# A change to a kernel

A Trainium2 kernel in Tile for eight cores. Each change is traced through the code before it is run; then its result is given, and at the end why.

## The inputs

From the reference program:

~~~python
kernel_name = 'mk_conv_attn_hybrid_d2_conv_nchw256_r4_436eb7'
~~~

The reference program's inputs, by name, type and shape, before any split over the cores:

~~~text
x: bfloat16 [16, 64, 16, 16]
L0_conv_W1: bfloat16 [64, 64]
L0_conv_b1: bfloat16 [64]
L0_conv_Wl: bfloat16 [9, 256, 128]
L0_conv_bl: bfloat16 [9, 128]
L0_conv_Wr: bfloat16 [9, 256, 128]
L0_conv_Wf: bfloat16 [128, 256]
L0_conv_bf: bfloat16 [256]
L0_conv_W2: bfloat16 [64, 64]
L0_conv_b2: bfloat16 [64]
L1_attn_W_in: bfloat16 [64, 256]
L1_attn_b_in: bfloat16 [256]
L1_attn_W_conv: bfloat16 [128, 128]
L1_attn_b_conv: bfloat16 [128]
L1_attn_A_log: bfloat16 [128, 16]
L1_attn_W_bc: bfloat16 [128, 32]
L1_attn_b_bc: bfloat16 [32]
L1_attn_W_dt: bfloat16 [128, 128]
L1_attn_b_dt: bfloat16 [128]
L1_attn_W_out: bfloat16 [128, 64]
L1_attn_b_out: bfloat16 [64]
L1_ffn_Wr: bfloat16 [64, 8]
L1_ffn_br: bfloat16 [8]
L1_ffn_ln_g: bfloat16 [8, 64]
L1_ffn_ln_b: bfloat16 [8, 64]
L1_ffn_W1: bfloat16 [8, 64, 256]
L1_ffn_b1: bfloat16 [8, 256]
L1_ffn_W2: bfloat16 [8, 256, 64]
L1_ffn_b2: bfloat16 [8, 64]
~~~

## The kernel

This version passes the check below. Parts that the changes do not touch are left out, as marked.

~~~python
import contextlib
import ml_dtypes
import numpy as np
import concourse.bass as bass
import concourse.tile as tile
from concourse import mybir
F = mybir.ActivationFunctionType
A = mybir.AluOpType
BF = mybir.dt.bfloat16
F32 = mybir.dt.float32
EDGES = [("A", "B"), ("B", "A"), ("A", "C"), ("C", "A"), ("B", "C"), ("C", "B"), ("A", "A"), ("B", "B"), ("C", "C")]
NODES = {"A": (0, 32), "B": (32, 48), "C": (48, 64)}
# ... lines 13 to 15 left out
def const_tables():
    eye = np.eye(128, dtype=np.float32)
    M = np.zeros((128, 134), np.float32)
    mask = np.zeros((128, 134), np.float32)
    ind9 = np.zeros((128, 128), np.float32)
    for b in range(2):
        M[np.arange(64), 64 * b + np.arange(64)] = 1
        mask[64 * b : 64 * b + 64, 64 * b : 64 * b + 64] = 1
        for ti, t in enumerate(TYPES):
            lo, hi = NODES[t]
            M[lo:hi, 128 + 2 * ti + b] = 1.0 / (hi - lo)
            mask[64 * b : 64 * b + 64, 128 + 2 * ti + b] = 1
            for i, e in enumerate(EDGES):
                if e[1] == t:
                    ind9[i, 64 * b + lo : 64 * b + hi] = 1
    pair = np.kron(np.eye(64), np.full((2, 2), 0.5)).astype(np.float32)
    bd = np.kron(np.eye(2), np.full((64, 64), 1.0 / 64)).astype(np.float32)
    bd0 = np.zeros((128, 128), np.float32)
    bd0[0:64] = 1.0 / 64
    cent = eye - bd
    Ez = np.zeros((128, 248), np.float32)
    Ez[np.arange(128), 120 + np.arange(128) // 16] = 1
    diag8 = np.tile(np.eye(8, dtype=np.float32).reshape(1, 64), (128, 1))
    S = np.zeros((128, 16, 8, 16), np.float32)
    for k in range(128):
        S[k, k // 8, k % 8, :] = 1
    b16 = lambda v: np.ascontiguousarray(v.reshape(128, -1).astype(ml_dtypes.bfloat16))
    raw = lambda v: np.ascontiguousarray(v).view(ml_dtypes.bfloat16)
    t1 = dict(pair=raw(pair), ident=b16(eye), M=b16(M), mask=b16(mask), cent=b16(cent), ind9=b16(ind9))
    t2 = dict(bd=b16(bd), bd0=b16(bd0), Ez=b16(Ez), diag8=b16(diag8))
    t3 = dict(S=b16(S))
    out = []
    for t in (t1, t2, t3):
        pos, cols = {}, 0
        for k, v in t.items():
            pos[k] = (cols, cols + v.shape[1])
            cols += v.shape[1]
        out.append((np.concatenate(list(t.values()), axis=1), pos))
    return out
def kernel(tc, ins, outs):
    nc = tc.nc
    out = outs[0]
    (c1v, c1p), (c2v, c2p), (c3v, c3p) = const_tables()
    with (
        tc.sbuf_pool(name="w", bufs=1) as wp,
        tc.sbuf_pool(name="s", bufs=2) as sp,
        tc.sbuf_pool(name="c", bufs=3) as cp,
        tc.sbuf_pool(name="a", bufs=12) as ap_,
        tc.psum_pool(name="big", bufs=3) as pbig,
        tc.psum_pool(name="mm", bufs=2) as pmm,
        tc.psum_pool(name="y", bufs=3) as py,
    ):
        def mm(dt=F32):
            return pmm.tile([128, 512], dt, name="mm")
        def big():
            return pbig.tile([128, 2, 256], F32, name="big")
        def W(shape, name, dt=BF):
            return wp.tile(shape, dt, name=name)
        ordered = contextlib.ExitStack()
        ordered.enter_context(tc.manual_schedule())
        nc.scalar.preload_act_table_set("natural_log_exp_and_others")
        q = nc.sync
        g = nc.gpsimd
        dup = lambda ap, n: ap.unsqueeze(0).broadcast_to([2, *n])
        half = lambda t: t[:]
        x = W([128, 256], "x")
        q.dma_start(out=x[:], in_=ins["x"][:].rearrange("b c h w -> (b c) (h w)"))
        w1d = W([128, 64], "w1d")
        c1 = W(list(c1v.shape), "c1")
        q.dma_start(out=c1[:], in_=nc.inline_tensor(c1v, "const_table_1")[:])
        q.dma_start(out=w1d[:], in_=dup(ins["L0_conv_W1"][:], [64, 64]))
        w1T = W([64, 129], "w1T")
        g.dma_start(out=w1T[:, 128:129], in_=ins["L0_conv_b1"][:].unsqueeze(1))
        wr = W([128, 9, 2, 128], "wr")
        for t in range(3):
            q.dma_start(out=wr[:, 3 * t : 3 * t + 3], in_=ins["L0_conv_Wr"][3 * t : 3 * t + 3].rearrange("i (p j) h -> p i j h", j=2))
        wl = W([128, 9, 2, 128], "wl")
        for t in range(3):
            q.dma_start(out=wl[:, 3 * t : 3 * t + 3], in_=ins["L0_conv_Wl"][3 * t : 3 * t + 3].rearrange("i (p j) h -> p i j h", j=2))
        wz = W([128, 512], "wz")
        nc.vector.memset(wz[:], 0.0)
        w2bd = W([128, 128], "w2bd")
        nc.vector.memset(w2bd[:], 0.0)
        for b in range(2):
            r = slice(64 * b, 64 * b + 64)
            q.dma_start(out=w2bd[r, r], in_=ins["L0_conv_W2"][:])
        wf = W([128, 256], "wf")
        q.dma_start(out=wf[:], in_=ins["L0_conv_Wf"][:])
        bl = W([9, 128], "bl")
# ... lines 105 to 112 stand in the diff
        nc.vector.memset(epsb[:], 1e-5)
        vec = W([32, 128], "vec")
        nc.vector.memset(vec[:], 0.0)
        wfu = W([128, 2, 128], "wfu")
        nc.gpsimd.memset(wfu[:], 0.0)
        wing = W([128, 2, 128], "wing")
        nc.vector.memset(wing[:], 0.0)
        R = W([128, 2, 72], "R")
        nc.vector.memset(R[:], 0.0)
        win = W([128, 256], "win")
        q.dma_start(out=win[:], in_=dup(ins["L1_attn_W_in"][:], [64, 256]))
        wconv = W([128, 128], "wconv")
        q.dma_start(out=wconv[:], in_=ins["L1_attn_W_conv"][:])
        c2 = W(list(c2v.shape), "c2")
        q.dma_start(out=c2[:], in_=nc.inline_tensor(c2v, "const_table_2")[:])
        wdt = W([128, 128], "wdt")
        q.dma_start(out=wdt[:], in_=ins["L1_attn_W_dt"][:])
        wbc = W([128, 32], "wbc")
        q.dma_start(out=wbc[:], in_=ins["L1_attn_W_bc"][:])
        c3 = W(list(c3v.shape), "c3")
        q.dma_start(out=c3[:], in_=nc.inline_tensor(c3v, "const_table_3")[:])
        w1f = W([64, 8, 256], "w1f")
        q.dma_start(out=w1f[:], in_=ins["L1_ffn_W1"][:].rearrange("e d h -> d e h"))
        wout = W([128, 64], "wout")
        q.dma_start(out=wout[:], in_=ins["L1_attn_W_out"][:])
        wrt = W([64, 8], "wrt")
        q.dma_start(out=wrt[:], in_=ins["L1_ffn_Wr"][:])
        w2f = W([128, 8, 2, 64], "w2f")
        q.dma_start(out=w2f[:], in_=ins["L1_ffn_W2"][:].rearrange("e (p j) d -> p e j d", j=2))
        g.dma_start(out=vec[0:16, :], in_=ins["L1_attn_A_log"][:].rearrange("(g c) n -> g (c n)", c=8))
        g.dma_start(out=vec[16:18, :], in_=ins["L1_attn_b_in"][:].rearrange("(a b) -> a b", a=2))
        g.dma_start(out=vec[18:19, :], in_=ins["L1_attn_b_conv"][:].unsqueeze(0))
        g.dma_start(out=vec[19:20, :], in_=ins["L1_attn_b_dt"][:].unsqueeze(0))
        g.dma_start(
# ... lines 147 to 152 stand in the diff
        b1f = W([8, 256], "b1f")
        g.dma_start(out=b1f[:], in_=ins["L1_ffn_b1"][:])
        woT = W([64, 129], "woT")
        g.dma_start(out=woT[:, 128:129], in_=ins["L1_attn_b_out"][:].unsqueeze(1))
        bo = W([1, 72], "bo")
# ... lines 158 to 165 stand in the diff
        ident, M, mask, cent, ind9 = part1("ident"), part1("M")[0:64, :], part1("mask"), part1("cent"), part1("ind9")
# ... lines 167 to 175 stand in the diff
        pw1 = mm(BF)
        nc.tensor.transpose(pw1[0:64, 0:128], w1d[:], ident)
        nc.scalar.copy(w1T[:, 0:128], pw1[0:64, 0:128])
        mv = W([128, 2], "mv", F32)
        nc.vector.bn_aggr(mv[:], st[:])
        nc.vector.scalar_tensor_tensor(mv[:, 1:2], mv[:, 0:1], mv[:, 0:1], mv[:, 1:2], A.mult, A.add)
        pg = mm()
        nc.tensor.matmul(pg[:, 0:2], pair, mv[:], start=True, stop=True)
        pxc = big()
        pxcv = pxc[:, 0, :]
        nc.tensor.matmul(pxcv, cent, x[:], start=True, stop=False)
        pw1b = big()
        nc.tensor.matmul(pw1b[:, 0, 0:134], w1T[:, 0:128], M, start=True, stop=True)
        po = py.tile([128, 512], F32, name="yp")
        warm(2)
        gm = W([128, 2], "gm", F32)
        nc.vector.tensor_copy(gm[:], pg[:, 0:2])
        gv = W([128, 1], "gv", F32)
        nc.vector.scalar_tensor_tensor(gv[:], gm[:, 0:1], gm[:, 0:1], gm[:, 1:2], A.mult, A.subtract)
        gr = W([128, 1], "gr", F32)
        nc.scalar.activation(gr[:], gv[:], F.Ln, bias=epsb[:], scale=-1.0)
        nc.scalar.activation(gr[:], gr[:], F.Exp, scale=-0.5)
        w1bd = W([128, 134], "w1bd")
        nc.vector.tensor_mul(w1bd[:], pw1b[:, 0, 0:134], mask)
        xn = W([128, 256], "xn")
        nc.vector.tensor_scalar(xn[:], x[:], gm[:, 0:1], gr[:], A.subtract, A.mult)
        warm(1)
        pb1 = big()
        nc.tensor.matmul(pb1[0:1, 0, 0:134], w1T[:, 128:129], M, start=True, stop=True)
        b1row = W([1, 134], "b1row")
        nc.scalar.copy(b1row[:], pb1[0:1, 0, 0:134])
        xv = xn[:].rearrange("p (f j) -> p j f", j=2)
        hf = W([128, 2, 134], "hf")
        phs = []
        for j in range(2):
            ph = mm()
            nc.tensor.matmul(ph[:, 0:134], xv[:, j, :], w1bd[:], start=True, stop=False)
            nc.tensor.matmul(ph[:, 0:134], ones[:, 0:128], b1row[:], start=False, stop=True)
            (nc.vector.tensor_copy if j == 0 else nc.scalar.copy)(hf[:, j, :], ph[:, 0:134])
        warm(1)
        ov = po[:, 0:128].rearrange("p (b n) -> p b n", b=2)
        nc.tensor.matmul(po[:, 0:128], bl[:], ind9[0:9, :], start=True, stop=False)
        for i, (src, dst) in enumerate(EDGES):
            lo, hi = NODES[dst]
            for j in range(2):
                nc.tensor.matmul(
                    ov[:, :, lo:hi], wr[:, i, j, :],
# ... lines 223 to 231 stand in the diff
            m = 128 + 2 * TYPES.index(src)
            for j in range(2):
                nc.tensor.matmul(
                    ov[:, :, lo:hi], wl[:, i, j, :],
# ... lines 236 to 242 stand in the diff
        nc.tensor.transpose(pw2[:, 0:128], w2bd[:], ident)
        w2T = W([128, 128], "w2T")
        nc.vector.tensor_copy(w2T[:], pw2[:, 0:128])
        pT2 = mm(BF)
# ... lines 247 to 281 stand in the diff
        warm(1)
        pvv = big()
        nc.tensor.matmul(pvv[:, 0, :], bd0, sq[:], start=True, stop=True)
        nc.tensor.matmul(pvv[:, 1, :], bd, sq[:], start=True, stop=True)
        pz0 = big()
        nc.tensor.matmul(pz0[:, 0, :], wfu[:, 0, :], xcb[:], start=True, stop=True)
        warm(2)
        lr = W([128, 2, 256], "lr", F32)
        nc.scalar.activation(lr[:, 0, :], pvv[:, 0, :], F.Ln, bias=epsb[:])
        nc.scalar.activation(lr[:, 0, :], lr[:, 0, :], F.Exp, scale=-0.5)
# ... lines 292 to 297 stand in the diff
        u = W([128, 2, 256], "u")
        gate = W([128, 2, 256], "gate")
# ... lines 300 to 307 stand in the diff
        b30 = W([128, 1], "b30", F32)
        def sigmoid(src, nbias, shape, name):
            e = sp.tile(shape, F32, name=name)
            nc.scalar.activation(e[:], src, F.Exp, bias=nbias, scale=-1.0)
            nc.scalar.activation(e[:], e[:], F.Ln, bias=1.0)
            nc.scalar.activation(e[:], e[:], F.Exp, scale=-1.0)
            return e
        def front_a(b):
            if b == 0:
                z = W([128, 256], "z0", F32)
                nc.vector.tensor_mul(z[:], pz0[:, 0, :], lr[:, 0, :])
            else:
                pz = big()
                nc.tensor.matmul(pz[:, 0, :], wfu[:, b, :], xl[:], start=True, stop=True)
                z = pz[:, 0, :]
            e = sigmoid(z[:] if b == 0 else z, bfu[:, 1:2], [128, 256], "sg")
            yield
            nc.vector.scalar_tensor_tensor(xc[:, b, :], z[:] if b == 0 else z, bfu[:, 0:1], e[:], A.add, A.mult)
        def front_b(b):
            pdt, pbc = big(), big()
            nc.tensor.matmul(pdt[:, 0, :], wdt[:], xc[:, b, :], start=True, stop=True)
            for k in range(2):
                nc.tensor.matmul(pbc[:, k, :], wbr[:, k].rearrange("p c n -> p (c n)"), xc[:, b, :], start=True, stop=True)
            e2 = sp.tile([128, 256], F32, name="sp")
            nc.scalar.activation(e2[:], pdt[:, 0, :], F.Exp, bias=vt[:, 19:20])
            nc.scalar.activation(e2[:], e2[:], F.Ln, bias=1.0)
            m30 = sp.tile([128, 256], F32, name="m30")
            if b == 0:
                yield
                nc.vector.tensor_scalar(m30[:], pdt[:, 0, :], vt[:, 19:20], 30.0, A.add, A.max)
                nc.vector.tensor_tensor(dt[:, b, :], e2[:], m30[:], A.min)
                nc.vector.tensor_mul(u[:, b, :], dt[:, b, :], xc[:, b, :])
                nc.vector.memset(dt[:, b, 0:1], 1e30)
                for k in range(2):
                    nc.scalar.activation(bcs[b][k][:], pbc[:, k, :], F.Identity, bias=vt[:, 20 + k : 21 + k])
            else:
                nc.scalar.activation(m30[:], pdt[:, 0, :], F.Relu, bias=b30[:])
                for k in range(2):
                    nc.scalar.activation(bcs[b][k][:], pbc[:, k, :], F.Identity, bias=vt[:, 20 + k : 21 + k])
                yield
                nc.vector.scalar_tensor_tensor(dt[:, b, :], m30[:], 30.0, e2[:], A.add, A.min)
                nc.vector.tensor_mul(u[:, b, :], dt[:, b, :], xc[:, b, :])
                nc.vector.memset(dt[:, b, 0:1], 1e30)
            for gi in range(4 if b == 0 else 0, 16):
                nc.sync.dma_start(out=uss[b][:, gi, :], in_=u[8 * gi : 8 * gi + 8, b, :].unsqueeze(1).broadcast_to([8, 16, 256]))
        def gates_a():
            pgt = big()
            for b in range(2):
                nc.tensor.matmul(pgt[:, b, :], wing[:, b, :], xl[:], start=True, stop=True)
            e = sigmoid(pgt[:], nvt[:, 17:18], [128, 2, 256], "sgg")
            yield
            nc.vector.scalar_tensor_tensor(gate[:], pgt[:], vt[:, 17:18], e[:], A.add, A.mult)
        def gates_b():
            pt = mm()
            nc.tensor.matmul(pt[:, 0:256], ident, x[:], start=True, stop=False)
            nc.tensor.matmul(pt[:, 0:256], ident, b2bc, start=False, stop=False)
            nc.tensor.matmul(pt[:, 0:256], w2bd[:], of[:], start=False, stop=True)
            nc.scalar.copy(tch[:], pt[:, 0:256])
# ... lines 366 to 372 stand in the diff
        def prep_w1(es):
            for e in es:
                if e < 5:
                    nc.vector.tensor_scalar(w1a[0:64, e, :], w1f[:, e, :], lgbT[:, e : e + 1], None, A.mult)
                else:
                    nc.scalar.activation(w1a[0:64, e, :], w1f[:, e, :], F.Copy, scale=lgbT[:, e : e + 1])
        def prep_b():
            zb = W([64, 8, 8], "zb")
            nc.gpsimd.tensor_mul(zb[:], diag8[0:64, :].rearrange("p (e k) -> p e k", e=8), lgbT[:, 8:16].unsqueeze(2).broadcast_to([64, 8, 8]))
            pr = mm()
            c64 = cent[0:64, 0:64]
            nc.tensor.matmul(pr[0:64, 0:8], c64, wrt[:], start=True, stop=True)
            nc.tensor.matmul(pr[64:128, 0:8], c64, wrt[:], start=True, stop=True)
            nc.tensor.matmul(pr[:, 8:16], ones[:, 0:128], brr[:], start=True, stop=True)
            pwT = mm(BF)
            nc.tensor.transpose(pwT[0:64, 0:128], wout[:], ident)
            nc.scalar.copy(R[0:64, 0, 64:72], pr[0:64, 0:8])
            nc.scalar.copy(R[64:128, 1, 64:72], pr[64:128, 0:8])
            nc.scalar.copy(brb[:], pr[:, 8:16])
            nc.scalar.copy(woT[:, 0:128], pwT[0:64, 0:128])
            yield
            pbb = mm()
            nc.tensor.matmul(pbb[0:8, 0:256], ident[0:8, 0:8], b1f[:], start=True, stop=False)
            for e in range(8):
                nc.tensor.matmul(pbb[0:8, 0:256], zb[:, e, :], w1f[:, e, :], start=False, stop=(e == 7))
            b1e = W([8, 256], "b1e")
            nc.scalar.copy(b1e[:], pbb[0:8, 0:256])
            nc.sync.dma_start(out=w1a[64:65, :, :], in_=b1e[:])
            yield
            pwo = mm()
            nc.tensor.matmul(pwo[:, 0:8], woT[:, 0:128], R[0:64, 0, 64:72], start=True, stop=True)
            nc.tensor.matmul(pwo[0:1, 8:16], woT[:, 128:129], R[0:64, 0, 64:72], start=True, stop=True)
# ... lines 405 to 418 stand in the diff
        def decay(s):
            b, c = divmod(s, 8)
            pa = big()
            for k in (0, 1, 0, 1) if s > 1 else (0, 1):
                nc.tensor.matmul(pa[:, k, :], S[:, 2 * c + k, :], dt[:, b, :], start=True, stop=True)
            a = ap_.tile([128, 2, 256], F32, name="a")
            for k in range(2):
                nc.scalar.activation(a[:, k, :], pa[:, k, :], F.Exp, scale=aneg[:, 2 * c + k : 2 * c + k + 1])
            a_[s] = a
        def drive(s):
            b, c = divmod(s, 8)
            bb = cp.tile([128, 2, 256], BF, name="bb", bufs=4)
            brep = bcs[b][0][:].unsqueeze(1).broadcast_to([128, 2, 256])
            if s < 2:
                pu = mm()[:].rearrange("p (k t) -> p k t", k=2)
                for k in range(2):
                    nc.tensor.matmul(pu[:, k, :], S[:, 2 * c + k, :], u[:, b, :], start=True, stop=True)
                nc.vector.tensor_mul(bb[:], pu, brep)
            else:
                eng = nc.gpsimd if s in POOL_BB else nc.vector
                eng.tensor_mul(bb[:], uss[b][:, 2 * c : 2 * c + 2, :], brep)
            bb_[s] = bb
        hs = {}
        def scan(s):
            h = cp.tile([128, 2, 256], BF, name="h")
            nc.vector.tensor_tensor_scan(fl(h), fl(a_.pop(s)), fl(bb_.pop(s)), 0.0, A.mult, A.add)
            hs[s] = h
        hcs = {}
        def read(s):
            b, c = divmod(s, 8)
            hc = cp.tile([128, 2, 256], BF, name="hc")
            eng = nc.vector if s == 15 else nc.gpsimd
            eng.tensor_mul(hc[:], hs.pop(s)[:], bcs[b][1][:].unsqueeze(1).broadcast_to([128, 2, 256]))
            hcs[s] = hc
        def gather(s):
            b, c = divmod(s, 8)
            hc = hcs.pop(s)
            if c == 0:
                yps[b] = py.tile([128, 512], F32, name="yp")
            for k in range(2):
                gi = 2 * c + k
# ... lines 460 to 568 stand in the diff
        fa = [front_a(0), front_a(1)]
        fb = [front_b(0), front_b(1)]
        ga, pb = gates_a(), prep_b()
        next(fa[0])
        prep_a()
        next(pb)
        warm(4)
        prep_w1(range(0, 5))
        finish(fa[0])
        next(fb[0])
        nc.scalar.activation(lr[:, 1, :], pvv[:, 1, :], F.Ln, bias=epsb[:])
        nc.scalar.activation(lr[:, 1, :], lr[:, 1, :], F.Exp, scale=-0.5)
        nc.gpsimd.tensor_mul(xl[:], xcb[:], lr[:, 1, :])
        warm(3)
        finish(fb[0])
        decay(0)
        drive(0)
# ... lines 586 to 628 stand in the diff
                    drive(s + 1)
                scan(s)
            else:
                drive(2)
# ... lines 633 to 651 stand in the diff
~~~

## The check

Each version is built for the chip and then run in the instruction-level simulator with its race detector on. The run must end, and the outputs must be finite and agree with the reference within bounds. A version can fail by a data race, a semaphore race, a deadlock, NaN or inf, wrong values, a read of memory that it has not written, or a refusal by the build. The simulator fills memory that was never written with NaN and refuses most reads of bytes that still belong to an earlier tile. Tile gives a tile its slot at its first write; tiles of one tag take their slots in the order in which the code first writes them, while other ready work may be reordered; a deadlock over slots is found when the kernel is built. The race detector takes semaphore waits and drains, with what follows from them, as order. Queue order serves between TensorE's matmuls and transposes, except in the row-tile case below; on another engine it does not order a compute instruction's write after an earlier compute instruction's read, whatever the distance. It also counts as data races, when nothing orders them, two engines on one PSUM bank and 32-partition quadrant, reads included; two matmuls from different row tiles of one tiling mode into one bank and quadrant; and two Pool instructions in which different Q7 cores both read or both write the same 16 partitions, the cores being counted from each operand's start partition. A wait on an engine's compute instruction covers its earlier compute instructions. Most reads of SBUF or PSUM bytes last written under another tensor's name are refused, padding included.

## Change 1, to the kernel above

~~~diff
--- before.py
+++ after.py
@@ -105,8 +105,6 @@
         g.dma_start(out=bl[:], in_=ins["L0_conv_bl"][:])
         bfr = W([1, 256], "bfr")
         g.dma_start(out=bfr[:], in_=ins["L0_conv_bf"][:].unsqueeze(0))
-        b2col = W([128, 1], "b2col")
-        g.dma_start(out=b2col[:], in_=dup(ins["L0_conv_b2"][:].unsqueeze(1), [64, 1]))
         ones = W([1, 256], "ones")
         nc.vector.memset(ones[:], 1.0)
         epsb = W([128, 1], "epsb", F32)
@@ -147,6 +145,8 @@
             out=vec[20:22, :].rearrange("k (c n) -> k c n", n=16),
             in_=ins["L1_attn_b_bc"][:].rearrange("(k n) -> k n", k=2).unsqueeze(1).broadcast_to([2, 8, 16]),
         )
+        b2col = W([128, 1], "b2col")
+        g.dma_start(out=b2col[:], in_=dup(ins["L0_conv_b2"][:].unsqueeze(1), [64, 1]))
         lgb = W([16, 64], "lgb")
         g.dma_start(out=lgb[0:8, :], in_=ins["L1_ffn_ln_g"][:])
         g.dma_start(out=lgb[8:16, :], in_=ins["L1_ffn_ln_b"][:])
@@ -158,8 +158,8 @@
         g.dma_start(out=bo[:, 0:64], in_=ins["L1_attn_b_out"][:].unsqueeze(0))
         brr = W([1, 8], "brr")
         g.dma_start(out=brr[:], in_=ins["L1_ffn_br"][:].unsqueeze(0))
-        b2f = W([1, 512], "b2f")
-        g.dma_start(out=b2f[:], in_=ins["L1_ffn_b2"][:].rearrange("e d -> (e d)").unsqueeze(0))
+        b2f = W([8, 64], "b2f")
+        g.dma_start(out=b2f[:], in_=ins["L1_ffn_b2"][:])
         part1 = lambda k: c1[:, c1p[k][0] : c1p[k][1]]
         part2 = lambda k: c2[:, c2p[k][0] : c2p[k][1]]
         pair = part1("pair").bitcast(F32)
@@ -167,9 +167,9 @@
         bd, bd0, Ez, diag8 = (part2(k) for k in ("bd", "bd0", "Ez", "diag8"))
         S = c3[:].rearrange("p (g m) -> p g m", g=16)
         junk = py.tile([128, 512], F32, name="yp")
-        def warm(n):
+        def warm(n, cols=512):
             for _ in range(n):
-                nc.tensor.matmul(junk[:], wz[:, 0:128], wz[:], start=True, stop=True)
+                nc.tensor.matmul(junk[:, 0:cols], wz[:, 0:128], wz[:, 0:cols], start=True, stop=True)
         warm(7)
         st = W([128, 6], "st", F32)
         nc.vector.bn_stats(st[:], x[:])
@@ -223,9 +223,7 @@
                     hf[:, j, 0:128].rearrange("p (b n) -> p b n", b=2)[:, :, lo:hi],
                     start=False, stop=False,
                 )
-        b2bc = b2col[:, 0:1].broadcast_to([128, 256])
         pf = big()
-        nc.tensor.matmul(pxcv, cent, b2bc, start=False, stop=False)
         nc.tensor.matmul(pf[:, 0, :], ones[:, 0:128], bfr[:], start=True, stop=False)
         for i, (src, dst) in enumerate(EDGES):
             lo, hi = NODES[dst]
@@ -236,7 +234,6 @@
                     hf[:, j, m : m + 2].unsqueeze(2).broadcast_to([128, 2, hi - lo]),
                     start=False, stop=(i == 8 and j == 1),
                 )
-        warm(1)
         orl = W([128, 128], "orl")
         nc.scalar.activation(orl[:], po[:, 0:128], F.Relu, scale=1.0 / 3)
         pw2 = mm(BF)
@@ -247,35 +244,37 @@
         nc.tensor.transpose(pT2[:, 0:128], win[:, 0:128], ident)
         winT = W([128, 128], "winT")
         nc.vector.tensor_copy(winT[:], pT2[:, 0:128])
+        warm(1, 128)
         nc.tensor.matmul(pf[:, 0, :], orl[:], wf[:], start=False, stop=True)
         pw2c = mm()
         nc.tensor.matmul(pw2c[:, 0:128], w2T[:], cent, start=True, stop=True)
-        w2c = W([128, 128], "w2c")
-        nc.vector.tensor_copy(w2c[:], pw2c[:, 0:128])
         of = W([128, 256], "of")
         nc.vector.tensor_copy(of[:, 0:128], pf[:, 0, 0:128])
         nc.scalar.copy(of[:, 128:256], pf[:, 0, 128:256])
+        w2c = W([128, 128], "w2c")
+        nc.scalar.copy(w2c[:], pw2c[:, 0:128])
         pT = mm(BF)
         nc.tensor.transpose(pT[:, 0:32], vec[:], ident[0:32, 0:32])
         vt = W([128, 32], "vt", F32)
         binb = W([128, 1], "binb")
         nc.vector.tensor_copy(binb[:], pT[:, 16:17])
         nc.vector.tensor_copy(vt[:], pT[:, 0:32])
-        warm(1)
-        nc.tensor.matmul(pxcv, w2c[:], of[:], start=False, stop=True)
         pwf = mm()
         nc.tensor.matmul(pwf[:, 0:128], winT[:], wconv[:], start=True, stop=True)
+        b2bc = b2col[:, 0:1].broadcast_to([128, 256])
+        nc.tensor.matmul(pxcv, cent, b2bc, start=False, stop=False)
+        nc.tensor.matmul(pxcv, w2c[:], of[:], start=False, stop=True)
         nc.tensor.matmul(pwf[:, 128:129], wconv[:], binb[:], start=True, stop=True)
         aneg = W([128, 16], "aneg", F32)
         nc.scalar.activation(aneg[:], vt[:, 0:16], F.Exp)
+        for b in range(2):
+            r = slice(64 * b, 64 * b + 64)
+            nc.vector.tensor_copy(wfu[r, b, :], pwf[r, 0:128])
+            nc.gpsimd.tensor_copy(wing[r, b, :], win[r, 128:256])
         sq = W([128, 256], "sq")
         nc.scalar.activation(sq[:], pxcv, F.Square)
         xcb = W([128, 256], "xcb")
         nc.vector.tensor_copy(xcb[:], pxcv)
-        for b in range(2):
-            r = slice(64 * b, 64 * b + 64)
-            nc.vector.tensor_copy(wfu[r, b, :], pwf[r, 0:128])
-            nc.gpsimd.tensor_copy(wing[r, b, :], win[r, 128:256])
         bfu = W([128, 2], "bfu", F32)
         nc.vector.tensor_add(bfu[:, 0:1], pwf[:, 128:129], vt[:, 18:19])
         nc.vector.tensor_scalar(bfu[:, 1:2], bfu[:, 0:1], -1.0, None, A.mult)
@@ -292,6 +291,12 @@
         xl = W([128, 256], "xl")
         wbr = W([128, 2, 8, 16], "wbr")
         nc.gpsimd.tensor_copy(wbr[:], wbc[:].rearrange("p (k n) -> p k n", k=2).unsqueeze(2).broadcast_to([128, 2, 8, 16]))
+        w1a = W([128, 8, 256], "w1a")
+        nc.gpsimd.memset(w1a[64:128], 0.0)
+        xas = [W([128, 256], f"xa{b}") for b in range(2)]
+        for b in range(2):
+            nc.gpsimd.memset(xas[b][64:128, :], 0.0)
+            nc.gpsimd.memset(xas[b][64:65, :], 1.0)
         nvt = W([128, 32], "nvt", F32)
         xc = W([128, 2, 256], "xc")
         dt = W([128, 2, 256], "dt")
@@ -300,8 +305,6 @@
         tch = W([128, 256], "tch")
         bcs = [[W([128, 256], f"bc{b}{k}") for k in range(2)] for b in range(2)]
         uss = [W([128, 16, 256], f"us{b}") for b in range(2)]
-        w1a = W([128, 8, 256], "w1a")
-        nc.gpsimd.memset(w1a[64:128], 0.0)
         wo = W([128, 72], "wo")
         brb = W([128, 8], "brb", F32)
         lgbT = W([64, 16], "lgbT", F32)
@@ -366,7 +369,8 @@
         def prep_a():
             pl = mm(BF)
             nc.tensor.transpose(pl[0:64, 0:16], lgb[:], ident[0:16, 0:16])
-            nc.vector.tensor_copy(lgbT[:], pl[0:64, 0:16])
+            nc.vector.tensor_scalar(lgbT[:, 0:8], pl[0:64, 0:8], (1.0 + 1e-5) ** -0.5, None, A.mult)
+            nc.vector.tensor_copy(lgbT[:, 8:16], pl[0:64, 8:16])
             nc.vector.tensor_scalar(nvt[:], vt[:], -1.0, None, A.mult)
             nc.vector.tensor_scalar(aneg[:], aneg[:], -1.0, None, A.mult)
             nc.vector.tensor_scalar(b30[:], vt[:, 19:20], -30.0, None, A.add)
@@ -405,14 +409,10 @@
             nc.scalar.copy(wo[:, 64:72], pwo[:, 0:8])
             nc.scalar.copy(bo[:, 64:72], pwo[0:1, 8:16])
             yield
-        mine = W([128, 256], "mine")
+        mines = [W([128, 256], f"mine{b}") for b in range(2)]
         nc.gpsimd.tensor_copy(R[0:64, 0, 0:64], ident[0:64, 0:64])
         nc.gpsimd.tensor_copy(R[64:128, 1, 0:64], ident[64:128, 64:128])
         nc.gpsimd.tensor_copy(wo[:, 0:64], wout[:])
-        xas = [W([128, 256], f"xa{b}") for b in range(2)]
-        for b in range(2):
-            nc.gpsimd.memset(xas[b][64:128, :], 0.0)
-            nc.gpsimd.memset(xas[b][64:65, :], 1.0)
         yps, a_, bb_ = {}, {}, {}
         fl = lambda t: t[:].rearrange("p k t -> p (k t)")
         POOL_BB = (3, 6, 10, 12, 14)
@@ -460,109 +460,126 @@
                 nc.tensor.matmul(yps[b][:, 0:256], Ez[:, 120 - 8 * gi : 248 - 8 * gi], hc[:, k, :], start=(gi == 0), stop=(gi == 15))
         eps = 1e-5
         eps2 = W([128, 1], "eps2", F32)
-        nc.gpsimd.memset(eps2[:], eps * eps)
+        nc.gpsimd.memset(eps2[:], eps * eps / (1.0 + eps))
+        tss = [slice(128 * i, 128 * i + 128) for i in range(2)]
         def warm2(n):
             for _ in range(n):
                 t = big()
                 nc.tensor.matmul(t[:].rearrange("p k t -> p (k t)"), wz[:, 0:128], wz[:], start=True, stop=True)
-        def ffn(b):
-            yp = yps[b]
-            yg = sp.tile([128, 256], BF, name="yg")
-            nc.vector.tensor_mul(yg[:], yp[:, 0:256], gate[:, b, :])
-            r = slice(64 * b, 64 * b + 64)
-            p2 = mm()
-            p2v = p2[:, 0:144].rearrange("p (i d) -> p i d", i=2)
-            for i in range(2):
-                ts = slice(128 * i, 128 * i + 128)
-                nc.tensor.matmul(p2v[:, i, :], tch[:, ts], R[:, b, :], start=True, stop=False)
-                nc.tensor.matmul(p2v[:, i, :], ones[:, 0:128], bo[:], start=False, stop=False)
-                nc.tensor.matmul(p2v[:, i, :], yg[:, ts], wo[:], start=False, stop=True)
-            yield
-            if b == 1:
-                warm2(6)
-            s6 = sp.tile([128, 2, 6], F32, name="s6")
-            mv2 = sp.tile([128, 2, 2], F32, name="mv2")
-            for i in range(2):
-                nc.vector.bn_stats(s6[:, i, :], p2v[:, i, 0:64])
-            for i in range(2):
-                nc.vector.bn_aggr(mv2[:, i, :], s6[:, i, :])
-            rs = sp.tile([128, 2, 2], F32, name="rs")
-            nc.scalar.activation(rs[:, 0, :], mv2[:, :, 1], F.Ln, bias=eps2[:], scale=1.0 + eps)
-            nc.scalar.activation(rs[:, 1, :], mv2[:, :, 1], F.Ln, bias=epsb[:])
-            nc.scalar.activation(rs[:], rs[:], F.Exp, scale=-0.5)
-            nc.scalar.preload_act_table_set("gelu_and_others")
-            yield
-            xt = sp.tile([128, 2, 64], BF, name="xt")
-            px = mm(BF)
-            xa = xas[b]
-            for i in range(2):
-                nc.vector.tensor_scalar(xt[:, i, :], p2v[:, i, 0:64], mv2[:, i, 0:1], rs[:, 0, i : i + 1], A.subtract, A.mult)
-                nc.tensor.transpose(px[0:64, 128 * i : 128 * i + 128], xt[:, i, :], ident)
-            lg = sp.tile([128, 2, 8], F32, name="lg")
-            m8 = sp.tile([128, 2, 8], F32, name="m8")
-            for i in range(2):
-                nc.vector.scalar_tensor_tensor(lg[:, i, :], p2v[:, i, 64:72], rs[:, 1, i : i + 1], brb[:], A.mult, A.add)
-            nc.vector.tensor_copy(xa[0:64, :], px[0:64, 0:256])
-            yield
-            for i in range(2):
-                nc.vector.max(m8[:, i, :], lg[:, i, :])
-            df = sp.tile([128, 2], F32, name="df")
-            nc.vector.tensor_sub(df[:], m8[:, :, 0], m8[:, :, 1])
-            tb = sp.tile([128, 2, 64], BF, name="tb")
-            nc.scalar.copy(tb[:], p2v[:, :, 0:64])
-            th = sp.tile([128, 2], F32, name="th")
-            wt = sp.tile([128, 2, 8], F32, name="wt")
-            wa = sp.tile([128, 2, 8], F32, name="wa")
-            phs, pyes, pes = {}, {}, {}
-            def hidden(e):
-                phs[e] = big()
+        b8 = lambda t: t.unsqueeze(2).broadcast_to([128, 2, 8])
+        class Ffn:
+            def __init__(self, b):
+                self.b, self.r = b, slice(64 * b, 64 * b + 64)
+                self.phs, self.pyes, self.pes = {}, {}, {}
+            def head(self):
+                self.p2 = mm()[:, 0:144].rearrange("p (i d) -> p i d", i=2)
+                for i in range(2):
+                    nc.tensor.matmul(self.p2[:, i, :], tch[:, tss[i]], R[:, self.b, :], start=(i == 0), stop=False)
+                    nc.tensor.matmul(self.p2[:, i, :], ones[:, 0:128], bo[:], start=False, stop=False)
+            def tokens(self):
+                yg = sp.tile([128, 256], BF, name="yg")
+                nc.vector.tensor_mul(yg[:], yps[self.b][:, 0:256], gate[:, self.b, :])
+                for i in range(2):
+                    nc.tensor.matmul(self.p2[:, i, :], yg[:, tss[i]], wo[:], start=False, stop=(i == 1))
+            def stats(self):
+                s6 = sp.tile([128, 2, 6], F32, name="s6")
+                self.mv2 = sp.tile([128, 2, 2], F32, name="mv2")
+                for i in range(2):
+                    nc.vector.bn_stats(s6[:, i, :], self.p2[:, i, 0:64])
+                for i in range(2):
+                    nc.vector.bn_aggr(self.mv2[:, i, :], s6[:, i, :])
+                self.rs = sp.tile([128, 2, 2], F32, name="rs")
+                var = self.mv2[:, :, 1]
+                if self.b == 0:
+                    nc.scalar.activation(self.rs[:, 0, :], var, F.Ln, bias=eps2[:])
+                    nc.scalar.activation(self.rs[:, 1, :], var, F.Ln, bias=epsb[:])
+                    nc.scalar.activation(self.rs[:], self.rs[:], F.Exp, scale=-0.5)
+                    nc.scalar.preload_act_table_set("gelu_and_others")
+                else:
+                    for k, e in enumerate((eps * eps / (1.0 + eps), eps)):
+                        nc.gpsimd.tensor_scalar(self.rs[:, k, :], var, e, -0.5, A.add, A.pow)
+            def norm(self):
+                xt = sp.tile([128, 2, 64], BF, name="xt")
+                px = pbig.tile([128, 1024], BF, name="big")
+                mv2, rs, p2 = self.mv2, self.rs, self.p2
+                xa = xas[self.b]
+                if self.b == 0:
+                    nmr = sp.tile([128, 2], F32, name="nmr")
+                    nc.vector.scalar_tensor_tensor(nmr[:], mv2[:, :, 0], -1.0, rs[:, 0, :], A.mult, A.mult)
+                for i in range(2):
+                    if self.b == 0:
+                        nc.scalar.activation(xt[:, i, :], p2[:, i, 0:64], F.Identity, bias=nmr[:, i : i + 1], scale=rs[:, 0, i : i + 1])
+                    else:
+                        nc.vector.tensor_scalar(xt[:, i, :], p2[:, i, 0:64], mv2[:, i, 0:1], rs[:, 0, i : i + 1], A.subtract, A.mult)
+                    nc.tensor.transpose(px[0:64, tss[i]], xt[:, i, :], ident)
+                self.tb = sp.tile([128, 2, 64], BF, name="tb")
+                nc.scalar.copy(self.tb[:], p2[:, :, 0:64])
+                if self.b == 0:
+                    nc.scalar.copy(xa[0:64, :], px[0:64, 0:256])
+                else:
+                    nc.vector.tensor_copy(xa[0:64, :], px[0:64, 0:256])
+            def route(self):
+                self.lg = sp.tile([128, 2, 8], F32, name="lg")
+                self.m8 = sp.tile([128, 2, 8], F32, name="m8")
+                for i in range(2):
+                    nc.vector.scalar_tensor_tensor(self.lg[:, i, :], self.p2[:, i, 64:72], self.rs[:, 1, i : i + 1], brb[:], A.mult, A.add)
+                for i in range(2):
+                    nc.vector.max(self.m8[:, i, :], self.lg[:, i, :])
+                self.df = sp.tile([128, 2], F32, name="df")
+                nc.vector.tensor_sub(self.df[:], self.m8[:, :, 0], self.m8[:, :, 1])
+                self.wt = sp.tile([128, 2, 8], F32, name="wt")
+                self.wa = sp.tile([128, 2, 8], F32, name="wa")
+                nc.vector.tensor_tensor(self.wa[:], self.lg[:], b8(self.m8[:, :, 1]), A.is_ge)
+                nc.vector.tensor_tensor(self.wt[:], self.lg[:], b8(self.m8[:, :, 0]), A.is_ge)
+            def tanh(self):
+                self.th = sp.tile([128, 2], F32, name="th")
+                nc.scalar.activation(self.th[:], self.df[:], F.Tanh, scale=0.5)
+            def weights(self):
+                eng = nc.gpsimd if self.b == 0 else nc.vector
+                wt, wa = self.wt, self.wa
+                wtb = sp.tile([128, 2, 8], BF, name="wtb")
+                self.wT = sp.tile([8, 256], BF, name="wT")
+                w2s = sp.tile([128, 2], F32, name="w2s")
+                eng.tensor_scalar(w2s[:], self.th[:], -0.5, 0.5, A.mult, A.add)
+                eng.tensor_mul(wa[:], wa[:], b8(w2s[:]))
+                eng.tensor_mul(wt[:], wt[:], b8(self.th[:]))
+                eng.tensor_add(wt[:], wt[:], wa[:])
+                eng.tensor_copy(wtb[:], wt[:])
+                pwt = pbig.tile([128, 1024], BF, name="big")
+                for i in range(2):
+                    nc.tensor.transpose(pwt[0:8, tss[i]], wtb[:, i, :], ident)
+                (nc.scalar.copy if self.b == 0 else nc.vector.tensor_copy)(self.wT[:], pwt[0:8, 0:256])
+            def hidden(self, e):
+                self.phs[e] = big()
                 for j in range(2):
-                    nc.tensor.matmul(phs[e][:, j, :], w1a[:, e, :].rearrange("p (f j) -> p j f", j=2)[:, j, :], xa[:], start=True, stop=True)
-            def weigh(k):
-                pes[k] = cp.tile([128, 2, 2, 64], BF, name="pe")
-                nc.vector.tensor_mul(pes[k][:], pyes.pop(k)[:], wt[:, :, 2 * k : 2 * k + 2].unsqueeze(3).broadcast_to([128, 2, 2, 64]))
-            def total(k):
-                pe = pes.pop(k)
-                for i in range(2):
-                    for m in range(2):
-                        nc.tensor.matmul(pfin[r, 128 * i : 128 * i + 128], pe[:, i, m, :], ident, start=False, stop=(k == 3 and i == 1 and m == 1))
-            if b == 1:
-                warm2(2)
-            hidden(0)
-            hidden(1)
-            pfin = mm()
-            for i in range(2):
-                nc.tensor.matmul(pfin[r, 128 * i : 128 * i + 128], tb[:, i, :], ident, start=(i == 0), stop=False)
-            for e in range(8):
+                    nc.tensor.matmul(self.phs[e][:, j, :], w1a[:, e, :].rearrange("p (f j) -> p j f", j=2)[:, j, :], xas[self.b][:], start=True, stop=True)
+            def residual(self):
+                self.pfin = mm()
+                for i in range(2):
+                    nc.tensor.matmul(self.pfin[self.r, tss[i]], self.tb[:, i, :], ident, start=(i == 0), stop=False)
+            def expert(self, e):
                 k = e // 2
                 he = cp.tile([128, 2, 256], BF, name="he")
-                nc.scalar.activation(he[:], phs.pop(e)[:], F.Gelu)
-                if e == 0:
-                    nc.scalar.activation(th[:], df[:], F.Tanh, scale=0.5)
-                    w2s = sp.tile([128, 2], F32, name="w2s")
-                    nc.vector.tensor_scalar(w2s[:], th[:], -0.5, 0.5, A.mult, A.add)
-                    b8 = lambda t: t.unsqueeze(2).broadcast_to([128, 2, 8])
-                    nc.vector.tensor_tensor(wa[:], lg[:], b8(m8[:, :, 1]), A.is_ge)
-                    nc.vector.tensor_tensor(wt[:], lg[:], b8(m8[:, :, 0]), A.is_ge)
-                    nc.vector.tensor_mul(wa[:], wa[:], b8(w2s[:]))
-                    nc.vector.tensor_mul(wt[:], wt[:], b8(th[:]))
-                    nc.vector.tensor_add(wt[:], wt[:], wa[:])
+                nc.scalar.activation(he[:], self.phs.pop(e)[:], F.Gelu)
                 if e + 2 < 8:
-                    hidden(e + 2)
+                    self.hidden(e + 2)
                 if e % 2 == 0:
-                    pyes[k] = py.tile([128, 2, 2, 64], F32, name="yp")
-                    nc.tensor.matmul(pyes[k][:].rearrange("p i e d -> p i (e d)"), ones[:, 0:128], b2f[:, 64 * e : 64 * e + 128].unsqueeze(1).broadcast_to([1, 2, 128]), start=True, stop=False)
+                    self.pyes[k] = py.tile([128, 2, 2, 64], F32, name="yp")
                 for i in range(2):
                     for j in range(2):
-                        nc.tensor.matmul(pyes[k][:, i, e % 2, :], he[:, j, 128 * i : 128 * i + 128], w2f[:, e, j, :], start=False, stop=(e % 2 == 1 and i == 1 and j == 1))
-                if e % 2 == 1:
-                    yield
-                    weigh(k)
-                    if k:
-                        total(k - 1)
-            total(3)
-            (nc.scalar.copy if b == 0 else nc.vector.tensor_copy)(mine[r, :], pfin[r, 0:256])
-            yield
+                        nc.tensor.matmul(self.pyes[k][:, i, e % 2, :], he[:, j, tss[i]], w2f[:, e, j, :], start=(e % 2 == 0 and i == 0 and j == 0), stop=(e % 2 == 1 and i == 1 and j == 1))
+            def weigh(self, k):
+                self.pes[k] = cp.tile([128, 2, 2, 64], BF, name="pe", bufs=4)
+                nc.vector.tensor_mul(self.pes[k][:], self.pyes.pop(k)[:], self.wt[:, :, 2 * k : 2 * k + 2].unsqueeze(3).broadcast_to([128, 2, 2, 64]))
+            def bias(self):
+                nc.tensor.matmul(self.pfin[self.r, 0:256], b2f[:], self.wT[:], start=False, stop=False)
+            def total(self, k):
+                pe = self.pes.pop(k)
+                for i in range(2):
+                    for m in range(2):
+                        nc.tensor.matmul(self.pfin[self.r, tss[i]], pe[:, i, m, :], ident, start=False, stop=(k == 3 and i == 1 and m == 1))
+            def done(self):
+                (nc.scalar.copy if self.b == 0 else nc.vector.tensor_copy)(mines[self.b][self.r, :], self.pfin[self.r, 0:256])
         def finish(gn):
             for _ in gn:
                 pass
@@ -586,43 +603,67 @@
         decay(1)
         scan(0)
         drive(1)
-        gen = [None]
+        decay(2)
+        f0, f1 = Ffn(0), Ffn(1)
         def fill(s):
             if s == 0:
-                decay(2)
                 next(fa[1])
+                decay(3)
                 next(pb)
             elif s == 1:
-                decay(3)
+                decay(4)
                 finish(fa[1])
                 next(pb)
                 gates_b()
             elif s == 2:
-                decay(4)
                 next(fb[1])
+                decay(5)
             elif s == 3:
-                decay(5)
+                decay(6)
                 finish(fb[1])
             elif s == 4:
-                decay(6)
+                decay(7)
                 next(ga)
             elif s == 5:
-                decay(7)
                 decay(8)
             elif s == 6:
-                finish(ga)
                 decay(9)
                 decay(10)
+                finish(ga)
             elif s in (7, 8):
                 decay(2 * s - 3)
                 decay(2 * s - 2)
+                if s == 8:
+                    f0.head()
+                    f0.tokens()
             elif s == 9:
                 decay(15)
+                f0.stats()
                 prep_w1(range(5, 8))
-                gen[0] = ffn(0)
-                next(gen[0])
-            elif s > 9:
-                next(gen[0], None)
+            elif s == 11:
+                f0.norm()
+                f0.route()
+                f0.hidden(0)
+                f0.hidden(1)
+                f0.residual()
+                f0.expert(0)
+                f0.tanh()
+                f0.expert(1)
+            elif s == 12:
+                f0.weights()
+                f0.expert(2)
+                f0.expert(3)
+            elif s == 13:
+                f0.bias()
+                f0.weigh(0)
+                f0.expert(4)
+                f0.expert(5)
+            elif s == 14:
+                f0.weigh(1)
+                f0.total(0)
+                f0.expert(6)
+                f0.expert(7)
+                f1.head()
         for s in range(16):
             if s:
                 if 2 < s + 1 < 16 and s + 1 not in POOL_BB:
@@ -633,19 +674,57 @@
             if s + 2 in POOL_BB:
                 drive(s + 2)
             read(s)
+            if s == 8:
+                gather(6)
+                gather(7)
             fill(s)
-            if s >= 1:
-                gather(s - 1)
-            if s >= 9:
-                warm2(2)
+            if s >= 2 and s not in (8, 9):
+                gather(s - 2)
+            if 9 <= s <= 12:
+                warm2(1)
+        gather(14)
+        f0.total(1)
         gather(15)
-        finish(gen[0])
-        nc.scalar.preload_act_table_set("natural_log_exp_and_others")
-        finish(ffn(1))
+        f0.weigh(2)
+        f0.weigh(3)
+        f1.tokens()
+        f0.total(2)
+        f0.total(3)
+        f0.done()
+        warm2(4)
+        f1.stats()
+        f1.norm()
+        f1.route()
+        f1.hidden(0)
+        f1.hidden(1)
+        f1.residual()
+        f1.expert(0)
+        f1.tanh()
+        f1.expert(1)
+        f1.weights()
+        f1.weigh(0)
+        f1.expert(2)
+        f1.expert(3)
+        f1.bias()
+        f1.weigh(1)
+        f1.total(0)
+        f1.expert(4)
+        f1.expert(5)
+        f1.weigh(2)
+        f1.total(1)
+        f1.expert(6)
+        f1.expert(7)
+        f1.weigh(3)
+        f1.total(2)
+        f1.total(3)
+        f1.done()
         ordered.close()
-        every = W([128, 8, 256], "every")
-        with tc.collective(replica_groups=[list(range(8))], shared_outs=[every[:]], sems=1) as cc:
-            (recv,) = cc.sems
-            inc = cc.remote_dma_broadcast_einops(every[:], mine[:], remote_sem=recv, repeat="R p f -> S p R f")
-            cc.wait_inc(recv, inc, acquire=[every[:]])
-        nc.sync.dma_start(out=out[:].rearrange("(r b) c h w -> (b c) r (h w)", r=8), in_=every[:])
+        every = [W([128, 8, 256], f"every{b}") for b in range(2)]
+        ov = out[:].rearrange("(r b) c h w -> b c r (h w)", r=8)
+        for b in range(2):
+            r = slice(64 * b, 64 * b + 64)
+            with tc.collective(replica_groups=[list(range(8))], shared_outs=[every[b][r]], sems=1) as cc:
+                (recv,) = cc.sems
+                inc = cc.remote_dma_broadcast_einops(every[b][r], mines[b][r, :], remote_sem=recv, repeat="R p f -> S p R f")
+                cc.wait_inc(recv, inc, acquire=[every[b][r]])
+            nc.sync.dma_start(out=ov[b], in_=every[b][r])
~~~

### Trace

1. The diff, in order.
 - `b2col` and its DMA move later on the Pool queue.
 - `b2f` goes from [1,512] to [8,64].
 - `warm` gains `cols`.
 - The `cent @ b2bc` matmul into `pxcv` moves behind `pwf`; one `warm(1)` goes, another becomes `warm(1, 128)`.
 - `w2c` is now copied by ScalarE after `of`; the `wfu`/`wing` copies precede `sq`.
 - `w1a`, `xas` and their memsets move up.
 - `lgbT[:, 0:8]` is scaled; `eps2` changes.
 - `mine` becomes `mines`.
 - `ffn` becomes class `Ffn`, with tags mm (2), big (3), yp (3), pe (4).
 - `fill`, the gather timing and the tail are rewritten.
 - One collective becomes two, on 64 partitions each.

2. `b2col`: who reads it before the write? `b2bc` is now made after `pwf`, just before `nc.tensor.matmul(pxcv, cent, b2bc, start=False, stop=False)`, and `gates_b` runs later. The tile is written by its DMA above both. The `pxcv` group still opens with `cent @ x` and ends with `w2c @ of`, alone in its bank. Closed.

3. The mm tag in the front: `pw2`, `pT2`, `pw2c`, `pT`, `pwf` on two slots. `pw2c` follows `pw2`'s copy. `pT` needs `pT2` read, which `winT` does. `pwf` needs `pw2c` or `pT` free; `nc.scalar.copy(w2c[:], pw2c[:, 0:128])` stands before both. No tile waits on a later reader.

4. `pwf[:, 128:129]` is written with start=True after `pwf[:, 0:128]`. By the Trainium skill's PSUM page a first matmul clears bits, not data, so `wfu`'s later read of columns 0:128 is sound. The VectorE reads follow both writes in the same tile, so Tile orders them.

5. Algebra of the norm. The old first scale was (var(1+eps)+eps²)^-0.5. The new one is (var+eps²/(1+eps))^-0.5, and (1+eps)^-0.5 sits in `lgbT[:, 0:8]`, which `prep_w1` multiplies into all eight experts. Columns 8:16, used by `zb`, are copied unscaled. With b=0, `nmr` = -mean·rs, and Identity gives p2·rs + nmr, the same value. With b=1, Pool computes (var+e)^-0.5 from SBUF operands, so no PSUM reaches Pool. Equal.

6. Activation tables: `f0.stats()` at s=9 loads the gelu set. Which Exp or Ln follow? `decay(15)` stands before it in the same branch; the gates ended at s=6, and `fb[1]` at s=3. After it come Copy, Identity, Gelu and Tanh; f1's roots are on Pool. The removed reload is not missed.

7. Gathers: s=2..7 gather 0..5; s=8 gathers 6 and 7 before `fill(8)`; s=9 none; s=10..15 gather 8..13; then 14 and 15. All sixteen occur once. `f0.tokens()` at s=8 reads `yps[0]` after gi=15. Live `hc` at `read(8)`: 6, 7, 8, since 5 went at s=7; three slots suffice. At `read(10)`: 8, 9, 10. At `read(15)`: 13, 14, 15. Fits exactly.

8. The yp tag: junk's last `warm` is before the scans, and `po` is long read. At s=11 `yps[1]` and `pyes[0]` are live; s=12 adds `pyes[1]`, making three. At s=13 `weigh(0)` precedes `expert(4)`; at s=14 `weigh(1)` precedes `expert(6)`. f1 begins `pyes[0]` after `f1.tokens()` and f0's last weigh. Fits.

9. The big tag: at s=11 `px`, `hidden(0)` and `hidden(1)` fill three. `expert(0)` reads hidden 0 and opens hidden 2, `px` being read by then; `expert(1)` opens hidden 3; `warm2(1)` takes the third. At s=12 `pwt` comes with hidden 2 and 3 live. Would a strict rotation hand it hidden 2's slot, whose Gelu follows `pwt`'s copy on ScalarE? The unchanged front answers: `pxc`, `pw1b` and `pb1` take three slots, then `pf` is written while `pxc` must live until after a matmul that needs `of` from `pf`. Rotation would have deadlocked there, so slots come from whichever is free, and the third is free. Likewise `pgt` (s=4 to s=6) leaves two slots for `decay(8..10)`, and `pz` (s=0 to s=1) two for `decay(3)` and `decay(4)`.

10. The mm tag later: `f0.p2` at s=8, `f0.pfin` at s=11. `f1.head()` at s=14 takes p2's slot, last read in `route` at s=11. `f1.residual` comes after `f0.done()`. `pb` and `gates_b` finished at s=1, so `R`, `wo`, `bo`, `brb` and `tch` are written before s=8.

11. Written bits. p2: i=0 starts and clears the bank; i=1's first matmul finds clear bits and overwrites; `bo` and `yg` add. `pyes`: start only at even e, i=0, j=0; the other three 64-column blocks are overwritten by their j=0 matmul and added to by j=1. `pfin`: i=0 clears the two quadrants of `r`, i=1 overwrites, `bias` and totals add. No second start lands in an open group.

12. The new bias: `b2f` [8,64] against `wT` [8,256] gives [64,256], the sum of weight × b2, replacing the bias formerly weighted through `pyes`. Weights: top 0.5+0.5th, second 0.5-0.5th, as before. `wT` is written before `bias` for both b. K=8 beside K=128 in one bank is not two row tiles of one mode. `pwt` and `px` are 1024 bf16 = 2048 bytes, one bank.

13. pe: at most three live of four (1, 2, 3 after the loop, 0 having been totalled at s=14). Pool instructions in `weights` all start at partition 0, so the cores agree. The `xas` memsets both start at 64, the `w1a` memset precedes the `b1e` DMA, and hidden needs row 64 as 1.0.

14. Decays: at most about six `a` tiles wait at s=8, of twelve. `decay(8)` at s=5 follows `finish(fb[1])` at s=3.

15. The collectives: `every[b][r]` is [64,8,256], and only half b of `mines[b]` is written, sent and read. `ov[b]` is [64,8,256] over rows 2r+b, the old order. Could a fast core's second increment meet the first wait? Each block takes its own `sems=1` and its own buffer; how the context hands semaphores out is not printed, so nothing shows a shared one. The SBUF growth is about 5 KiB, far from full.

16. Forecast: no fault is established. The riskiest new access is `pwt` among two live hidden tiles, closed by the third slot being free at s=12; the residue is the pair of half-height collectives and the Pool pow. A pass is expected.

Verdict before the run: it passes the check (chance of passing: 77 in 100).

### Result

The version was refused by the build.

~~~text
AssertionError: tensor_scalar on nc.gpsimd: op0=add and op1=pow must each be one of bypass, add, subtract, mult, max, min, is_equal, is_gt, is_ge, is_le, is_lt, the Pool engine's TENSOR_SCALAR op set (neuron-cc: NCC_IXCG966 "Instruction engine check failed (Pool)"; a bit-vector op pair is a Vector-engine-only form there, NCC_IBIR766). not_equal and the bit-vector ops run on nc.vector.tensor_scalar; divide, pow, mod and abs_max on neither engine's tensor_scalar
~~~

## Trying a fix

The build refuses a `tensor_scalar` on `nc.gpsimd` with op0=add and op1=pow. The change brings it in with `nc.gpsimd.tensor_scalar(self.rs[:, k, :], var, e, -0.5, A.add, A.pow)`, the branch of `stats` for b=1. SBUF operands do not help: the op itself is outside the op set of Pool's `tensor_scalar`, and the message refuses pow on VectorE's `tensor_scalar` too, so swapping engines for this call is no cure. The repair must supply (var+e)^-0.5 for both values of e. ScalarE's Ln and Exp already do this for b=0 with `eps2` and `epsb`. For b=1 the gelu set is active since `f0.stats()`, so the logarithm-and-exponential set must be loaded first and gelu again afterwards. The other printed Pool `tensor_scalar`, for `w2s`, uses mult and add, which are allowed.

~~~diff
--- before.py
+++ after.py
@@ -491,12 +491,10 @@
                 self.rs = sp.tile([128, 2, 2], F32, name="rs")
                 var = self.mv2[:, :, 1]
-                if self.b == 0:
-                    nc.scalar.activation(self.rs[:, 0, :], var, F.Ln, bias=eps2[:])
-                    nc.scalar.activation(self.rs[:, 1, :], var, F.Ln, bias=epsb[:])
-                    nc.scalar.activation(self.rs[:], self.rs[:], F.Exp, scale=-0.5)
-                    nc.scalar.preload_act_table_set("gelu_and_others")
-                else:
-                    for k, e in enumerate((eps * eps / (1.0 + eps), eps)):
-                        nc.gpsimd.tensor_scalar(self.rs[:, k, :], var, e, -0.5, A.add, A.pow)
+                if self.b == 1:
+                    nc.scalar.preload_act_table_set("natural_log_exp_and_others")
+                nc.scalar.activation(self.rs[:, 0, :], var, F.Ln, bias=eps2[:])
+                nc.scalar.activation(self.rs[:, 1, :], var, F.Ln, bias=epsb[:])
+                nc.scalar.activation(self.rs[:], self.rs[:], F.Exp, scale=-0.5)
+                nc.scalar.preload_act_table_set("gelu_and_others")
             def norm(self):
                 xt = sp.tile([128, 2, 64], BF, name="xt")
~~~

No pow remains in the printed code, and both halves take their roots from the form the b=0 branch already uses. All of f0's Gelu and Tanh calls stand before `f1.stats()`, and f1's stand after the second gelu load, so each function meets its own set. No tile or slot is added. The refusal came at build time, so it may have hidden faults behind it: the two half-height collectives with sliced `shared_outs`, or a race in the rewritten schedule, remain untried. Chance of passing: 77 in 100.

The patched version passed the check.

The run confirms that the build accepts the version without the Pool pow and that the check passes, schedule and both collectives included; the patched version was not run on a chip. The patch cures the fault for the check. It gives up the roots of `f1` on Pool: they return to ScalarE, with a load of the logarithm set before them and of the gelu set after.

## Why change 1 failed

The deciding rule comes from the message: both ops of a Pool `tensor_scalar` must be in that instruction's op set, wherever the operands lie. The call is traced when `f1.stats()` runs, so the build stops there; `f0` takes the other branch, and data and schedule play no part. Before the change `ffn` took the roots of both halves with ScalarE's Ln and Exp, so no pow was asked of any engine.

On a chip. The build refuses this version, so no program exists and nothing reaches a chip.

The trace in hindsight. Step 5 went wrong. It read "Pool computes (var+e)^-0.5 from SBUF operands, so no PSUM reaches Pool" and closed with "Equal": the memory and the algebra were tested, but whether Pool's `tensor_scalar` has `A.pow` was assumed. The printed call carries engine, instruction and both ops, which is what had to be held against the op set. The Pool `tensor_scalar` in `weights` uses only mult and add, so pow was a new op for that engine. Step 16 named "the Pool pow" as residue without testing it.

Step 6 rested on the same call: the reload was not missed only while the roots of `f1` were on Pool. The patched version brings it back.

Step 13 miscounts `pe`: "at most three live" with 1, 2 and 3 after the loop. `f0.total(1)` stands before `f0.weigh(2)`, so at most two are live in either half, by program order. The conclusion that four slots suffice stands.

To carry over. When a change moves arithmetic onto Pool, check each op of the call against the op set of that very instruction, not only operand memory and the formula: here `pow` was refused in `tensor_scalar` on Pool, though the operands were in SBUF and the algebra was right.
